# A change to a kernel

A Trainium2 kernel in Tile for eight cores. Each change is traced through the code before it is run; then its result is given, and at the end why.

## The inputs

From the reference program:

~~~python
kernel_name = 'mk_conv_seq_d1_conv_nchw512_3e84c6'
def setup_float32(seed: int = 0):
    np.random.seed(seed)
    _w = jnp.asarray
    def _rec_inputs():
        import jax
        import jax.numpy as jnp
        _gk = jax.random.key(0)
        x = -0.0001732 + 1 * jax.random.normal(jax.random.fold_in(_gk, 1), (4, 512, 48, 48), jnp.float32)
        return x
    x = _rec_inputs()
    def _L0_conv_setup():
        import math
        import jax, jax.numpy as jnp
        import numpy as np
        EPS = 1e-05
        NUM_GROUPS = 32
        def _group_norm(x, scale, bias):
            b, c, h, w = x.shape
            xr = x.reshape(b, NUM_GROUPS, c // NUM_GROUPS, h, w)
            mean = xr.mean(axis=(2, 3, 4), keepdims=True)
            var = xr.var(axis=(2, 3, 4), keepdims=True)
            xn = ((xr - mean) * jax.lax.rsqrt(var + EPS)).reshape(b, c, h, w)
            return xn * scale[None, :, None, None] + bias[None, :, None, None]
        key = jax.random.key(0)
        ks = jax.random.split(key, 4)
        B, C, H, W = (4, 512, 48, 48)
        return {'x': jax.random.normal(ks[0], (B, C, H, W), dtype=jnp.float32), 'gn_scale': jnp.ones((C,), dtype=jnp.float32), 'gn_bias': jnp.zeros((C,), dtype=jnp.float32), 'qkv_w': jax.random.normal(ks[1], (3 * C, C), dtype=jnp.float32) * (1.0 / math.sqrt(C)), 'qkv_b': jnp.zeros((3 * C,), dtype=jnp.float32), 'proj_w': jax.random.normal(ks[2], (C, C), dtype=jnp.float32) * (1.0 / math.sqrt(C)), 'proj_b': jnp.zeros((C,), dtype=jnp.float32), 'num_heads': 8}
    _L0_conv_all = _L0_conv_setup()
    _L0_conv_in = {k: v for k, v in _L0_conv_all.items() if k in ('gn_scale', 'gn_bias', 'qkv_w', 'qkv_b', 'proj_w', 'proj_b', )}
    del _L0_conv_all
    return {
        "x": x,
        "L0_conv_gn_scale": _L0_conv_in["gn_scale"],
        "L0_conv_gn_bias": _L0_conv_in["gn_bias"],
        "L0_conv_qkv_w": _L0_conv_in["qkv_w"],
        "L0_conv_qkv_b": _L0_conv_in["qkv_b"],
        "L0_conv_proj_w": _L0_conv_in["proj_w"],
        "L0_conv_proj_b": _L0_conv_in["proj_b"],
    }
def setup_inputs():
    return {k: jnp.asarray(v).astype(jnp.bfloat16) for k, v in setup_float32(0).items()}
~~~

## The kernel

This version passes the check below.

~~~python
import numpy as np
from concourse import mybir
import concourse.bass as bass
from concourse.libnrt import PhysicalAddress, get_dma_mask_from_physical, logical_to_physical_core_id
from concourse.masks import make_identity
BF = mybir.dt.bfloat16
F16 = mybir.dt.float16
F32 = mybir.dt.float32
I32 = mybir.dt.int32
ACT = mybir.ActivationFunctionType
ALU = mybir.AluOpType
ET = mybir.EngineType
AX = mybir.AxisListType
T = 1152
NT = T // 128
CHUNKS = [(0, 256), (256, 256), (512, 256), (768, 256), (1024, 128)]
VW = 65
KV = T + NT * 2 * VW
SCALE = float(np.float16(1.0 / np.sqrt(np.sqrt(64.0)))) ** 2
GROUP = [list(range(8))]
def input_shard_spec():
    return {"x": (("core_a", "core_b"), None, "hbm", None)}
def _phys(arm, rank):
    lg = arm.logical - arm.logical % 8 + rank
    return logical_to_physical_core_id(lg, arm.node_id_4 & 1, trn_type="TRN2")
def _route(arm, rank, engines=16):
    me, to = arm.pa.phys, _phys(arm, rank)
    free = get_dma_mask_from_physical(me, to)
    mine = [e for e in range(16) if free >> e & 1][:engines]
    pa = PhysicalAddress.from_phys(to)
    return dict(pid=pa.pnc, routing_id=pa.rid, dma_engine_mask=sum(1 << e for e in mine)), len(mine)
def kernel(tc, ins, outs):
    nc = tc.nc
    x_in = ins["x"][0].rearrange("(ct p) h w -> p ct (h w)", p=128)
    gsc, gbi = ins["L0_conv_gn_scale"], ins["L0_conv_gn_bias"]
    qkv_w, qkv_b = ins["L0_conv_qkv_w"], ins["L0_conv_qkv_b"]
    proj_w, proj_b = ins["L0_conv_proj_w"], ins["L0_conv_proj_b"]
    out = outs[0]
    import contextlib
    with contextlib.ExitStack() as es:
        P = lambda name, bufs: es.enter_context(tc.sbuf_pool(name=name, bufs=bufs))
        cst = P("cst", 1)
        wpool = P("wnat", 3)
        ppool = P("pexp", 13)
        npool = P("norm", 2)
        spool = P("small", 1)
        apool = P("aT", 3)
        S_ps = es.enter_context(tc.psum_pool(name="S", bufs=2))
        F_ps = es.enter_context(tc.psum_pool(name="F", bufs=1))
        A_ps = es.enter_context(tc.psum_pool(name="A", bufs=1))
        x_sb = cst.tile([128, 4, T], BF, name="x_sb")
        xn = cst.tile([128, 4, T], BF, name="xn")
        wT = [cst.tile([128, 4, 384], BF, name=f"wT{h}") for h in range(4)]
        pT = cst.tile([128, 4, 512], BF, name="pT")
        q_sb = [cst.tile([128, T], F16, name=f"q{h}") for h in range(4)]
        kv_own = [cst.tile([128, KV], F16, name=f"kvo{h}") for h in range(4)]
        kv_par = [cst.tile([128, KV], F16, name=f"kvp{h}") for h in range(4)]
        SENDS = [(4, w) for _, w in CHUNKS[:4]] + [(2, CHUNKS[4][1])] * 2
        y_sb = {}
        recv = [cst.tile([128, 7, n * w], BF, name=f"recv{g}") for g, (n, w) in enumerate(SENDS)]
        stat = cst.tile([128, 8], F32, name="stat")
        stat_par = cst.tile([128, 8], F32, name="stat_par")
        ident = cst.tile([128, 128], BF, name="ident")
        G = cst.tile([128, 128], F32, name="G")
        vecs = cst.tile([128, 32], F32, name="vecs")
        vb = cst.tile([128, 512], BF, name="vb")
        rows = cst.tile([20, 128], BF, name="rows")
        colf = cst.tile([128, 20], F32, name="colf")
        cc = es.enter_context(tc.collective(
            replica_groups=GROUP, sems=11,
            shared_outs=[stat_par[:]] + [t[:] for t in kv_par] + [t[:] for t in recv]))
        sems = cc.sems
        w_view = qkv_w.rearrange("(s h p) c -> p h s c", s=3, h=4, p=128)
        pw_view = proj_w.rearrange("(o p) c -> p o c", p=128)
        for ct in range(4):
            nc.sync.dma_start(out=x_sb[:, ct, :], in_=x_in[:, ct, :])
        wn = [None] * 4
        def load_w(h):
            wn[h] = wpool.tile([128, 3, 512], BF, name=f"wn{h}", tag="wn")
            if h > 1:
                nc.gpsimd.tensor_copy(wn[h][:, 0, 0:1], stat_par[:, 0:1])
            nc.sync.dma_start(out=wn[h][:], in_=w_view[:, h])
        load_w(0)
        nc.sync.dma_start(out=rows[0:4, :], in_=gsc.rearrange("(c p) -> c p", p=128))
        nc.sync.dma_start(out=rows[4:8, :], in_=gbi.rearrange("(c p) -> c p", p=128))
        nc.sync.dma_start(out=rows[8:16, :], in_=qkv_b[0:1024].rearrange("(c p) -> c p", p=128))
        nc.sync.dma_start(out=rows[16:20, :], in_=proj_b.rearrange("(c p) -> c p", p=128))
        nc.sync.dma_start(out=vb[:], in_=qkv_b[1024:1536].rearrange("(o c) -> o c", o=1).broadcast_to([128, 512]))
        load_w(1)
        pwn = wpool.tile([128, 4, 512], BF, name="pwn", tag="pwn", bufs=1)
        one = spool.tile([128, 1], F32, name="one")
        nc.vector.memset(one[:], 1.0)
        seen = spool.tile([128, 2, 1], F32, name="seen")
        warm = spool.tile([128, 1], F32, name="warm")
        nc.scalar.activation(out=warm[:], in_=one[:], func=ACT.Sqrt)
        make_identity(nc, ident[:])
        nc.gpsimd.memset(G[:], 1.0 / 32.0)
        Gv = G[:].rearrange("p (g c) -> p g c", c=16)
        nc.gpsimd.affine_select(out=Gv, in_=Gv, compare_op=ALU.is_ge, fill=0.0, base=0,
                                pattern=[[-16, 8], [0, 16]], channel_multiplier=1)
        nc.gpsimd.affine_select(out=Gv, in_=Gv, compare_op=ALU.is_ge, fill=0.0, base=15,
                                pattern=[[16, 8], [0, 16]], channel_multiplier=-1)
        for h in range(4):
            ones = kv_own[h][:, T:].rearrange("p (j d) -> p j d", d=VW)[:, :, 64:65]
            nc.gpsimd.memset(ones, 1.0)
        bn = spool.tile([128, 4, 3, 6], F32, name="bn")
        junk = spool.tile([128, T], BF, name="junk")
        acc = spool.tile([128, 2], F32, name="acc")
        sq = spool.tile([128, 4], F32, name="sq")
        st = stat[:].rearrange("p (c k) -> p c k", k=2)
        nc.scalar.activation(out=junk[:], in_=x_sb[:, 1, :], func=ACT.Identity, accum_out=acc[:, 0:1])
        nc.scalar.activation(out=junk[:], in_=x_sb[:, 1, :], func=ACT.Square, accum_out=acc[:, 1:2])
        for ct in (0, 2, 3):
            for c in range(3):
                nc.vector.bn_stats(out=bn[:, ct, c, :], in_=x_sb[:, ct, c * 384:(c + 1) * 384])
            nc.vector.bn_aggr(out=st[:, ct, :], in_=bn[:, ct])
            nc.vector.scalar_tensor_tensor(out=st[:, ct, 1:2], in0=st[:, ct, 0:1], scalar=st[:, ct, 0:1],
                                           in1=st[:, ct, 1:2], op0=ALU.mult, op1=ALU.add)
        nc.gpsimd.tensor_scalar(out=st[:, 1, :], in0=acc[:], scalar1=1.0 / T, scalar2=0.0, op0=ALU.mult, op1=ALU.add)
        def send_pair(dst, src, sem):
            for arm in tc.SwitchCoreId([ET.Pool], n=128):
                r, n = _route(arm, arm.logical % 8 ^ 1)
                assert n == 16
                cc.remote_dma(dst, src, remote_sem=sem, **r)
            cc.wait_inc(sem, 16, acquire=[dst])
        send_pair(stat_par[:], stat[:], sems[0])
        load_w(2)
        load_w(3)
        nc.gpsimd.tensor_copy(pwn[:, 0, 0:1], stat_par[:, 0:1])
        nc.sync.dma_start(out=pwn[:], in_=pw_view)
        def bank_pair(dt=F32, n=512):
            return [F_ps.tile([128, n], dt, name=f"F{b}", tag=f"F{b}")[:] for b in range(2)]
        def s_pair(dt=F32, n=512):
            t = S_ps.tile([128, 2, n], dt, name="S", tag="S")
            return [t[:, b, :] for b in range(2)]
        def normalize(ct, lo, n, eng):
            o, i_ = xn[:, ct, lo:lo + n], x_sb[:, ct, lo:lo + n]
            if eng is nc.scalar:
                nc.scalar.activation(out=o, in_=i_, func=ACT.Identity, scale=ga[:, ct:ct + 1], bias=gb[:, ct:ct + 1])
            else:
                eng.tensor_scalar(out=o, in0=i_, scalar1=ga[:, ct:ct + 1], scalar2=gb[:, ct:ct + 1],
                                  op0=ALU.mult, op1=ALU.add)
        with tc.manual_schedule(engines={ET.PE, ET.Activation}):
            TR = 66.0
            def w_fill(h, copies, pair=bank_pair):
                st = {}
                def tr(k):
                    if k == 0:
                        st["ps"] = pair(BF, 1024)
                    for ct in range(4):
                        o = k % 2 * 512 + ct * 128
                        nc.tensor.transpose(st["ps"][k // 2][:, o:o + 128], wn[h][:, k, ct * 128:(ct + 1) * 128], ident[:])
                    if k == 2:
                        for i, copy in enumerate(copies):
                            copy(wT[h][:, :, i * 128:(i + 1) * 128],
                                 st["ps"][i // 2][:, i % 2 * 512:i % 2 * 512 + 512].rearrange("p (c o) -> p c o", c=4))
                return [(4 * TR + 200, lambda k=k: tr(k)) for k in range(3)]
            def p_fill():
                st = {}
                def tr(ct):
                    if ct == 0:
                        st["ps"] = bank_pair(BF, 1024)
                    for o in range(4):
                        nc.tensor.transpose(st["ps"][ct // 2][:, (ct % 2 * 4 + o) * 128:(ct % 2 * 4 + o + 1) * 128],
                                            pwn[:, o, ct * 128:(ct + 1) * 128], ident[:])
                    if ct % 2:
                        nc.vector.tensor_copy(pT[:, ct - 1:ct + 1, :].rearrange("p c o -> p (c o)"), st["ps"][ct // 2])
                return [(4 * TR + 200, lambda ct=ct: tr(ct)) for ct in range(4)]
            def run(fill):
                for _, fn in fill:
                    fn()
            cps = s_pair(BF, 1024)[0]
            nc.tensor.transpose(cps[:, 0:20], rows[:], ident[0:20, 0:20])
            nc.scalar.copy(colf[:], cps[:, 0:20])
            gam, bet, bqk, pbf = colf[:, 0:4], colf[:, 4:8], colf[:, 8:16], colf[:, 16:20]
            late = []
            run(w_fill(0, [nc.scalar.copy] * 2 + [lambda *a: late.append(a)], s_pair))
            def warm_up(n):
                for _ in range(n):
                    nc.tensor.matmul(wps[0][:, 0:256], lhsT=ident[:], rhs=x_sb[:, 0, 0:256], start=True, stop=True)
            wps = bank_pair()
            warm_up(2)
            gps = A_ps.tile([128, 512], F32, name="av0")
            nc.tensor.matmul(gps[:, 0:8], lhsT=G[:], rhs=stat[:], start=True, stop=False)
            warm_up(1)
            nc.tensor.matmul(gps[:, 0:8], lhsT=G[:], rhs=stat_par[:], start=False, stop=True)
            warm_up(12)
            sm4 = lambda name: spool.tile([128, 4], F32, name=name)
            gm = gps[:, 0:8].rearrange("p (c k) -> p c k", k=2)
            msq, var, sd, rs, ga, mg, nb, gb = map(sm4, ["msq", "var", "sd", "rs", "ga", "mg", "nb", "gb"])
            nc.scalar.activation(out=msq[:], in_=gm[:, :, 0], func=ACT.Square)
            nc.vector.tensor_tensor(out=var[:], in0=gm[:, :, 1], in1=msq[:], op=ALU.subtract)
            nc.vector.tensor_scalar(out=var[:], in0=var[:], scalar1=0.0, scalar2=1e-5, op0=ALU.max, op1=ALU.add)
            nc.scalar.activation(out=sd[:], in_=var[:], func=ACT.Sqrt)
            nc.scalar.activation(out=warm[:], in_=sd[:, 0:1], func=ACT.Exp, scale=-1.0)
            nc.vector.tensor_tensor(out=mg[:], in0=gm[:, :, 0], in1=gam, op=ALU.mult)
            nc.vector.reciprocal(out=rs[:], in_=sd[:])
            nc.vector.tensor_tensor(out=ga[:], in0=rs[:], in1=gam, op=ALU.mult)
            nc.vector.tensor_tensor(out=nb[:], in0=rs[:], in1=mg[:], op=ALU.mult)
            nc.vector.tensor_tensor(out=gb[:], in0=bet, in1=nb[:], op=ALU.subtract)
            for ct in range(4):
                normalize(ct, 0, 256, nc.scalar if ct == 3 else nc.vector)
            for ct in range(4):
                normalize(ct, 512, 640, nc.gpsimd)
            for ct in range(2):
                normalize(ct, 256, 256, nc.vector)
            ROWS = [slice(0, 64), slice(64, 128)]
            paused = set()
            def order(ps):
                with tc.high_priority():
                    nc.vector.tensor_copy(seen[:, 0, :], ps[0][:, 0:1])
                    nc.vector.tensor_copy(seen[:, 1, :], ps[1][:, 0:1])
            def proj_fill(jobs, full=False, act="", pair=bank_pair):
                st = {}
                ops = []
                for flip in range(1 if full else 2):
                    for ct in range(4):
                        for i in range(max(map(len, jobs))):
                            ops.append((ct, flip, i))
                def mm(ct, flip, i):
                    for r in range(2):
                        b = r ^ flip
                        if i >= len(jobs[b]):
                            continue
                        rw, (kind, h, a, n) = slice(0, 128) if full else ROWS[r], jobs[b][i]
                        o = sum(j[3] for j in jobs[b][:i])
                        dst = st["ps"][b][:, o:o + n]
                        if kind == "v":
                            e0 = 256 + (a % 128)
                            lhsT, rhs = xn[rw, ct, a // 128 * 128:a // 128 * 128 + 128], wT[h][rw, ct, e0:e0 + n]
                        else:
                            s0 = 0 if kind == "q" else 128
                            lhsT, rhs = wT[h][rw, ct, s0:s0 + 128], xn[rw, ct, a:a + n]
                        nc.tensor.matmul(dst, lhsT=lhsT, rhs=rhs, start=(ct == 0 and flip == 0 and i == 0),
                                         stop=(ct == 3 and (full or flip == 1)), skip_group_check=True)
                def drain(eng):
                    for b in range(2):
                        o = i = 0
                        while i < len(jobs[b]):
                            kind, h, a, n = jobs[b][i]
                            if kind == "v":
                                m = 1
                                while n == 128 and i + m < len(jobs[b]) and jobs[b][i + m][0] == "v":
                                    m += 1
                                j0, e0, ne = a // 128, a % 128 // 64, n // 64
                                dst = kv_own[h][:, T:].rearrange("p (j e d) -> p j e d", e=2, d=VW)
                                bias = vb[:, h * 128 + a % 128:h * 128 + a % 128 + n]
                                bias = bias.rearrange("p (o e d) -> p o e d", o=1, d=64).broadcast_to([128, m, ne, 64])
                                nc.vector.tensor_tensor(
                                    out=dst[:, j0:j0 + m, e0:e0 + ne, 0:64],
                                    in0=st["ps"][b][:, o:o + m * n].rearrange("p (j e d) -> p j e d", j=m, d=64),
                                    in1=bias, op=ALU.add)
                            else:
                                m = 1
                                si = 0 if kind == "q" else 1
                                dst, src = (q_sb, kv_own)[si][h][:, a:a + n], st["ps"][b][:, o:o + n]
                                bias = bqk[:, si * 4 + h:si * 4 + h + 1]
                                if kind in eng:
                                    nc.scalar.activation(out=dst, in_=src, func=ACT.Identity, bias=bias)
                                else:
                                    nc.vector.tensor_scalar(out=dst, in0=src, scalar1=bias, scalar2=None, op0=ALU.add)
                            o += m * n
                            i += m
                def step(k):
                    if k == 0:
                        st["ps"] = pair()
                    mm(*ops[k])
                    if not full and 2 * (k + 1) == len(ops):
                        order(st["ps"])
                    if k + 1 == len(ops):
                        drain(act)
                def cost(op):
                    ns = [sum(e[3] for e in j) for j in jobs]
                    return 0.0 if op[2] else (sum(ns) if full else max(ns)) * 0.52
                fns = [(cost(ops[k]), lambda k=k: step(k)) for k in range(len(ops))]
                if not full:
                    paused.add(fns[len(ops) // 2 - 1][1])
                return fns
            q = lambda h, a, n: [("q", h, a, n)]
            k_ = lambda h, a, n: [("k", h, a, n)]
            v = lambda h, *js: [("v", h, j * 128, 128) for j in js]
            def send_kv(h):
                send_pair(kv_par[h][:], kv_own[h][:], sems[1 + h])
            units = [(0, c) for c in range(4)] + [(h, c) for h in range(1, 4) for c in range(3)]
            units += [(h, 3) for h in range(1, 4)] + [(h, 4) for h in range(4)]
            unit = {hc: u for u, hc in enumerate(units)}
            P_t, S_t, AV, aT, an_t = {}, {}, {}, {}, {}
            def steps_of(u):
                w = CHUNKS[units[u][1]][1]
                n = 512 // w
                return [(u, list(range(j, min(j + n, 18)))) for j in range(0, 18, n)]
            def kt(h, j):
                t = kv_own[h] if j < NT else kv_par[h]
                return t[:, j % NT * 128:(j % NT + 1) * 128]
            def vt(h, j):
                t = kv_own[h] if j < NT else kv_par[h]
                return t[:, T:].rearrange("p (j e d) -> p j e d", e=2, d=VW)[:, j % NT]
            def QK(st_):
                u, js = st_
                h, c = units[u]
                lo, w = CHUNKS[c]
                s_t = S_t[u, js[0]] = S_ps.tile([128, 2, 512], F32, name="S", tag="S")
                for i, j in enumerate(js):
                    k = kt(h, j)
                    for e, rw in enumerate(ROWS):
                        nc.tensor.matmul(s_t[:, e, i * w:(i + 1) * w], lhsT=k[rw], rhs=q_sb[h][rw, lo:lo + w],
                                         start=True, stop=True, skip_group_check=True)
            def EXP(st_):
                u, js = st_
                n = len(js) * CHUNKS[units[u][1]][1]
                p = P_t[u, js[0]] = ppool.tile([128, 2, 512], BF, name="P")
                nc.scalar.activation(out=p[:, :, 0:n], in_=S_t.pop((u, js[0]))[:, :, 0:n], func=ACT.Exp, scale=SCALE)
            def AVM(st_):
                u, js = st_
                h, c = units[u]
                w = CHUNKS[c][1]
                nt = w // 128
                if js[0] == 0:
                    AV[u] = [A_ps.tile([128, 512], F32, name=f"av{r}") for r in range(2)]
                p = P_t.pop((u, js[0]))
                for i, j in enumerate(js):
                    v = vt(h, j)
                    for e in range(2):
                        for t in range(nt):
                            n = e * nt + t
                            o = i * w + t * 128
                            for r, rw in enumerate(ROWS):
                                nc.tensor.matmul(AV[u][r][:, n * VW:(n + 1) * VW], lhsT=p[rw, e, o:o + 128],
                                                 rhs=v[rw, e, :], start=(j == 0 and n == 0), stop=(j == 17),
                                                 skip_group_check=True)
                if js[-1] == 17:
                    with tc.high_priority():
                        norm(u)
            def norm(u):
                nt = CHUNKS[units[u][1]][1] // 128
                n = 2 * nt
                a0, a1 = AV.pop(u)
                tmp = npool.tile([128, 4 * VW], F32, name="tmp")
                nc.vector.tensor_copy(tmp[:, 0:n * VW], a1[:, 0:n * VW])
                sm = npool.tile([128, 4, VW], F32, name="sm")
                nc.vector.tensor_tensor(out=sm[:, 0:n].rearrange("p n d -> p (n d)"), in0=a0[:, 0:n * VW],
                                        in1=tmp[:, 0:n * VW], op=ALU.add)
                rec = npool.tile([128, 4, 1], F32, name="rec")
                nc.vector.reciprocal(out=rec[:, 0:n], in_=sm[:, 0:n, 64:65])
                an = an_t[u] = npool.tile([128, 2, 2, 64], BF, name="an", bufs=4)
                nc.vector.tensor_tensor(out=an[:, 0:nt].rearrange("p t e d -> p e t d"),
                                        in0=sm[:, 0:n, 0:64].rearrange("p (e t) d -> p e t d", e=2),
                                        in1=rec[:, 0:n].rearrange("p (e t) o -> p e t o", e=2).broadcast_to([128, 2, nt, 64]),
                                        op=ALU.mult)
            def a_fill(hcs, s=False):
                def go():
                    ps = s_pair(BF, 1024)[0] if s else F_ps.tile([128, 1024], BF, name="F0", tag="F0")[:]
                    o = 0
                    for h, c in hcs:
                        w = CHUNKS[c][1]
                        if c not in aT:
                            aT[c] = apool.tile([128, 4, 256], BF, name=f"aT{c % 4}", bufs=1)
                        an = an_t.pop(unit[h, c])
                        for t in range(w // 128):
                            nc.tensor.transpose(ps[:, o + t * 128:o + (t + 1) * 128],
                                                an[:, t].rearrange("p e d -> p (e d)"), ident[:])
                        o += w
                    o = 0
                    for h, c in hcs:
                        w = CHUNKS[c][1]
                        nc.vector.tensor_copy(aT[c][:, h, 0:w], ps[:, o:o + w])
                        o += w
                return [(200 + TR * sum(CHUNKS[c][1] // 128 for _, c in hcs), go)]
            lst = {}
            def last_fill(hs):
                c = len(CHUNKS) - 1
                lo, w = CHUNKS[c]
                def go():
                    if 0 in hs:
                        lst["ps"] = bank_pair()
                        for oc in range(4):
                            nc.tensor.matmul(lst["ps"][oc % 2][:, oc // 2 * w:(oc // 2 + 1) * w], lhsT=ident[:],
                                             rhs=x_sb[:, oc, lo:lo + w], start=oc < 2, stop=False, skip_group_check=True)
                    for oc in range(4):
                        for h in hs:
                            nc.tensor.matmul(lst["ps"][oc % 2][:, oc // 2 * w:(oc // 2 + 1) * w],
                                             lhsT=pT[:, h, oc * 128:(oc + 1) * 128], rhs=aT[c][:, h, 0:w],
                                             start=False, stop=h == 3, skip_group_check=True)
                    if 3 in hs:
                        for g in (4, 5):
                            y_sb[g] = apool.tile([128, 2, w], BF, name=f"y{g}", bufs=1)
                        for oc in range(4):
                            o, i = y_sb[c + oc // 2][:, oc % 2, :], lst["ps"][oc % 2][:, oc // 2 * w:(oc // 2 + 1) * w]
                            if oc % 2:
                                nc.scalar.activation(out=o, in_=i, func=ACT.Identity, bias=pbf[:, oc:oc + 1])
                            else:
                                nc.vector.tensor_scalar(out=o, in0=i, scalar1=pbf[:, oc:oc + 1], scalar2=None, op0=ALU.add)
                return [(200 + (4 * len(hs) + (4 if 0 in hs else 0)) * TR, go)]
            def o_fill(c, ocs, full=False):
                lo, w = CHUNKS[c]
                st = {}
                if c not in y_sb:
                    y_sb[c] = apool.tile([128, 4, w], BF, name=f"y{c % 2}", bufs=1)
                ops = [(h, flip, i) for flip in range(1 if full else 2) for h in range(4) for i in range(len(ocs) // 2)]
                def step(k):
                    h, flip, i = ops[k]
                    if k == 0:
                        st["ps"] = bank_pair()
                    for r in range(2):
                        b, rw = r ^ flip, slice(0, 128) if full else ROWS[r]
                        oc = ocs[2 * i + b]
                        nc.tensor.matmul(st["ps"][b][:, i * w:(i + 1) * w], lhsT=pT[rw, h, oc * 128:(oc + 1) * 128],
                                         rhs=aT[c][rw, h, 0:w], start=(h == 0 and flip == 0 and i == 0),
                                         stop=(h == 3 and (full or flip == 1)), skip_group_check=True)
                    if not full and 2 * (k + 1) == len(ops):
                        order(st["ps"])
                    if k + 1 == len(ops):
                        for i in range(len(ocs)):
                            nc.vector.scalar_tensor_tensor(
                                out=y_sb[c][:, ocs[i], :], in0=st["ps"][i % 2][:, i // 2 * w:(i // 2 + 1) * w],
                                scalar=pbf[:, ocs[i]:ocs[i] + 1], in1=x_sb[:, ocs[i], lo:lo + w],
                                op0=ALU.add, op1=ALU.add)
                fns = [(w * 0.52, lambda k=k: step(k)) for k in range(len(ops))]
                paused.add(fns[len(ops) // 2 - 1][1])
                return fns
            def gather(g):
                c, ocs = (g, range(4)) if g < 4 else (4, range(2 * g - 8, 2 * g - 6))
                lo, w = CHUNKS[c]
                sem = sems[5 + g]
                for arm in tc.SwitchCoreId([ET.Pool, ET.SP], n=512):
                    rank = arm.logical % 8
                    if rank == 0:
                        total = 0
                        for r in range(1, 8):
                            total += bin(get_dma_mask_from_physical(_phys(arm, r), arm.pa.phys)).count("1")
                        cc.wait_inc(sem, total, acquire=[recv[g][:]])
                        for r in range(8):
                            o = out[r // 2].rearrange("(oc p) h w -> p oc (h w)", p=128)
                            o = o[:, ocs[0]:ocs[-1] + 1, r % 2 * T + lo: r % 2 * T + lo + w]
                            src = y_sb[g][:] if r == 0 else recv[g][:, r - 1, :].rearrange("p (oc w) -> p oc w", w=w)
                            nc.sync.dma_start(out=o, in_=src)
                    else:
                        rt, n = _route(arm, 0)
                        cc.remote_dma(recv[g][:, rank - 1, :], y_sb[g][:].rearrange("p o w -> p (o w)"),
                                      remote_sem=sem, **rt)
            OWN = 3
            allsteps = [steps_of(u) for u in range(len(units))]
            seq = [allsteps[u][i] for i in range(4) for u in range(OWN)]
            for u in range(OWN):
                seq += allsteps[u][4:]
            for u in range(OWN, len(units)):
                seq += allsteps[u]
            avseq = [s_ for u in range(len(units)) for s_ in allsteps[u]]
            pos = {(s_[0], s_[1][0]): i for i, s_ in enumerate(seq)}
            n = len(seq)
            last = {u: max(i for i, s_ in enumerate(seq) if s_[0] == u) for u in range(len(units))}
            end = {units[u]: last[u] for u in last}
            queue = []
            def at(step, pieces):
                queue.append((step, pieces))
            call = lambda fn, *a: [(0, lambda: fn(*a))]
            def a_pair():
                return [A_ps.tile([128, 512], F32, name=f"av{b}")[:] for b in range(2)]
            at(0, proj_fill([k_(0, 512, 256), k_(0, 768, 256)], True, pair=a_pair))
            at(0, proj_fill([v(0, 0, 1, 2, 3), v(0, 4, 5, 6, 7)], True))
            at(0, proj_fill([k_(0, 1024, 128), v(0, 8)], True, pair=a_pair))
            at(0, call(send_kv, 0))
            at(0, proj_fill([q(0, 768, 256), []], True))
            at(end[0, 3] + 4, a_fill([(0, c) for c in range(4)]))
            for h in range(1, 3):
                at(end[h, 2] + 4, a_fill([(h, c) for c in range(3)]))
            for h in range(1, 4):
                at(0, w_fill(h, [nc.vector.tensor_copy] * 3))
                at(0, proj_fill([q(h, 0, 512), k_(h, 0, 512)]))
                at(0, proj_fill([v(h, 0, 1, 2, 3), v(h, 4, 5, 6, 7)]))
                at(0, proj_fill([k_(h, 512, 512), q(h, 512, 256) + k_(h, 1024, 128) + v(h, 8)]))
                at(0, call(send_kv, h))
            at(0, p_fill())
            at(0, proj_fill([q(0, 1024, 128) + q(1, 768, 384), q(2, 768, 384)]))
            at(0, proj_fill([q(3, 768, 256), q(3, 1024, 128)], True))
            for c in range(3):
                t = end[3, c] + 4
                at(t, a_fill([(3, c)]))
                at(t, o_fill(c, [0, 1]))
                at(t, o_fill(c, [2, 3]))
                at(t, call(gather, c))
            at(end[2, 3] + 4, a_fill([(1, 3), (2, 3)]))
            t = end[3, 3] + 3
            at(t, a_fill([(3, 3)]))
            at(t, o_fill(3, [0, 1]))
            at(t, o_fill(3, [2, 3]))
            at(t, call(gather, 3))
            at(end[1, 4] + 4, a_fill([(0, 4), (1, 4)]))
            at(end[2, 4] + 3, a_fill([(2, 4)]))
            at(end[2, 4] + 3, last_fill(range(3)))
            state = {"ops": [], "t": 0, "credit": 0.0}
            def pump(g, budget):
                state["credit"] = min(state["credit"], 350.0) + budget
                while True:
                    if not state["ops"]:
                        nxt = next((e for e in queue if e[0] <= g), None)
                        if nxt is None or (sum(c for c, _ in nxt[1]) and g < state["t"]):
                            return
                        queue.remove(nxt)
                        state["ops"] = list(nxt[1])
                    cost, fn = state["ops"][0]
                    if cost and state["credit"] <= 0:
                        return
                    state["busy"] = state.get("busy", 0) + cost
                    fn()
                    state["credit"] -= cost
                    state["ops"].pop(0)
                    if fn in paused:
                        paused.discard(fn)
                        return
                    if not state["ops"]:
                        if state.pop("busy"):
                            state["t"] = g + (3 if g > 6 else 0)
            run(proj_fill([q(0, 0, 256), k_(0, 0, 256)], True, act="q"))
            nc.scalar.copy(*late[0])
            for ct in range(2, 4):
                normalize(ct, 256, 256, nc.vector)
            run(proj_fill([q(0, 256, 256), k_(0, 256, 256)], True, pair=s_pair))
            QK(seq[0])
            run(proj_fill([q(0, 512, 256), []], True))
            QK(seq[1])
            ai = hold = 0
            for g in range(n):
                EXP(seq[g])
                if g + 2 < n:
                    QK(seq[g + 2])
                budget = 1060.0 if g < 4 else 650.0
                for _ in range(2 if g > 4 else 0):
                    if ai < n and g >= hold and pos[avseq[ai][0], avseq[ai][1][0]] <= g - 1:
                        AVM(avseq[ai])
                        if avseq[ai][1][-1] == 17:
                            hold = g + 2
                        ai += 1
                        budget -= 264.0
                pump(g, budget)
            while ai < n:
                AVM(avseq[ai])
                ai += 1
            g = n + 10
            while queue or state["ops"]:
                pump(g, 10.0 ** 6)
                g += 10
            run(a_fill([(3, 4)], True))
            run(last_fill([3]))
            gather(4)
            gather(5)
~~~

## The check

Each version is built for the chip and then run in the instruction-level simulator with its race detector on. The run must end, and the outputs must be finite and agree with the reference within bounds. A version can fail by a data race, a semaphore race, a deadlock, NaN or inf, wrong values, a read of memory that it has not written, or a refusal by the build. The simulator fills memory that was never written with NaN and refuses most reads of bytes that still belong to an earlier tile. Tile gives a tile its slot at its first write; tiles of one tag take their slots in the order in which the code first writes them, while other ready work may be reordered; a deadlock over slots is found when the kernel is built.

## Change 1, to the kernel above

~~~diff
--- before.py
+++ after.py
@@ -66,6 +66,8 @@
         vb = cst.tile([128, 512], BF, name="vb")
         rows = cst.tile([20, 128], BF, name="rows")
         colf = cst.tile([128, 20], F32, name="colf")
+        recs = cst.tile([128, 5, 4, 4], F32, name="recs")
+        flags = [cst.tile([1, 1], I32, name=f"flag{i}") for i in range(3)]
         cc = es.enter_context(tc.collective(
             replica_groups=GROUP, sems=11,
             shared_outs=[stat_par[:]] + [t[:] for t in kv_par] + [t[:] for t in recv]))
@@ -88,6 +90,8 @@
         nc.sync.dma_start(out=vb[:], in_=qkv_b[1024:1536].rearrange("(o c) -> o c", o=1).broadcast_to([128, 512]))
         load_w(1)
         pwn = wpool.tile([128, 4, 512], BF, name="pwn", tag="pwn", bufs=1)
+        oneb = spool.tile([128, 1], BF, name="oneb")
+        nc.vector.memset(oneb[:], 1.0)
         one = spool.tile([128, 1], F32, name="one")
         nc.vector.memset(one[:], 1.0)
         seen = spool.tile([128, 2, 1], F32, name="seen")
@@ -340,7 +344,8 @@
                 sm = npool.tile([128, 4, VW], F32, name="sm")
                 nc.vector.tensor_tensor(out=sm[:, 0:n].rearrange("p n d -> p (n d)"), in0=a0[:, 0:n * VW],
                                         in1=tmp[:, 0:n * VW], op=ALU.add)
-                rec = npool.tile([128, 4, 1], F32, name="rec")
+                h, c = units[u]
+                rec = recs[:, c, h, :].rearrange("p (n o) -> p n o", o=1)
                 nc.vector.reciprocal(out=rec[:, 0:n], in_=sm[:, 0:n, 64:65])
                 an = an_t[u] = npool.tile([128, 2, 2, 64], BF, name="an", bufs=4)
                 nc.vector.tensor_tensor(out=an[:, 0:nt].rearrange("p t e d -> p e t d"),
@@ -366,6 +371,79 @@
                         nc.vector.tensor_copy(aT[c][:, h, 0:w], ps[:, o:o + w])
                         o += w
                 return [(200 + TR * sum(CHUNKS[c][1] // 128 for _, c in hcs), go)]
+            def flag_fill(i, cs):
+                def go():
+                    n = 2 * CHUNKS[cs[0]][1] // 128
+                    r = recs[:, cs[0]:cs[-1] + 1, :, 0:n]
+                    mm = npool.tile([128, 2], F32, name="mm")
+                    nc.vector.tensor_reduce(out=mm[:, 0:1], in_=r, op=ALU.max, axis=AX.XYZ)
+                    nc.vector.tensor_reduce(out=mm[:, 1:2], in_=r, op=ALU.min, axis=AX.XYZ)
+                    bad = npool.tile([128, 2], BF, name="bad")
+                    nc.vector.tensor_scalar(out=bad[:, 0:1], in0=mm[:, 0:1], scalar1=1e18, scalar2=None, op0=ALU.is_gt)
+                    nc.vector.scalar_tensor_tensor(out=bad[:, 1:2], in0=mm[:, 1:2], scalar=1e-30, in1=bad[:, 0:1],
+                                                   op0=ALU.is_lt, op1=ALU.add)
+                    ps = F_ps.tile([128, 512], F32, name="F0", tag="F0") if i < 2 else S_ps.tile(
+                        [128, 2, 512], F32, name="S", tag="S")[:, 0, :]
+                    nc.tensor.matmul(ps[0:1, 0:1], lhsT=bad[:, 1:2], rhs=oneb[:], start=True, stop=True)
+                    nc.vector.tensor_copy(flags[i][:], ps[0:1, 0:1])
+                return [(300, go)]
+            def slow_softmax(c):
+                lo, w = CHUNKS[c]
+                pieces = [(kv, a, min(512, T - a)) for kv in (kv_own, kv_par) for a in range(0, T, 512)]
+                flat = [wn[i][:].rearrange("p s c -> p (s c)") for i in range(1, 4)]
+                def row(transposed, j):
+                    if j < 12:
+                        return flat[2 * transposed][:, j * 128:j * 128 + 128]
+                    j += 6 * transposed - 12
+                    return flat[1][:, j * 128:j * 128 + 128]
+                for h in range(4):
+                    for t in range(w // 128):
+                        q0 = lo + t * 128
+                        an = npool.tile([128, 2, 64], BF, name="an_s")
+                        for e, rw in enumerate(ROWS):
+                            def scores(i):
+                                kv, a, n = pieces[i]
+                                ps = F_ps.tile([128, 512], F32, name=f"F{i % 2}", tag=f"F{i % 2}")
+                                nc.tensor.matmul(ps[:, 0:n], lhsT=q_sb[h][rw, q0:q0 + 128], rhs=kv[h][rw, a:a + n],
+                                                 start=True, stop=True)
+                                return ps[:, 0:n]
+                            top = npool.tile([128, 8], F32, name="top")
+                            for i in range(6):
+                                nc.vector.tensor_reduce(out=top[:, i:i + 1], in_=scores(i), op=ALU.max, axis=AX.X)
+                            nc.vector.tensor_reduce(out=top[:, 6:7], in_=top[:, 0:6], op=ALU.max, axis=AX.X)
+                            nc.vector.tensor_scalar(out=top[:, 7:8], in0=top[:, 6:7], scalar1=-SCALE, scalar2=None,
+                                                    op0=ALU.mult)
+                            for i in range(6):
+                                sc = scores(i)
+                                kv, a, n = pieces[i]
+                                for j in range(n // 128):
+                                    g = (i // 3) * NT + a // 128 + j
+                                    nc.scalar.activation(out=row(0, g), in_=sc[:, j * 128:j * 128 + 128], func=ACT.Exp,
+                                                         scale=SCALE, bias=top[:, 7:8])
+                            for b in range(3):
+                                ps = F_ps.tile([128, 1024], BF, name="F0", tag="F0")
+                                for j in range(6):
+                                    nc.tensor.transpose(ps[:, j * 128:j * 128 + 128], row(0, 6 * b + j), ident[:])
+                                to = flat[2][:, b * 768:b * 768 + 768] if b < 2 else flat[1][:, 768:1536]
+                                nc.vector.tensor_copy(to, ps[:, 0:768])
+                            ps = F_ps.tile([128, 512], F32, name="F1", tag="F1")
+                            for j in range(18):
+                                nc.tensor.matmul(ps[:, 0:VW], lhsT=row(1, j), rhs=vt(h, j)[:, e, :],
+                                                 start=j == 0, stop=j == 17)
+                            nc.vector.reciprocal(out=top[:, 0:1], in_=ps[:, 64:65])
+                            nc.vector.tensor_scalar(out=an[:, e, :], in0=ps[:, 0:64], scalar1=top[:, 0:1], scalar2=None,
+                                                    op0=ALU.mult)
+                        ps = F_ps.tile([128, 1024], BF, name="F0", tag="F0")
+                        nc.tensor.transpose(ps[:, 0:128], an[:].rearrange("p e d -> p (e d)"), ident[:])
+                        nc.vector.tensor_copy(aT[c][:, h, t * 128:t * 128 + 128], ps[:, 0:128])
+            def guard(i, cs):
+                bad = nc.values_load(flags[i][:], engines=[ET.PE, ET.Activation, ET.DVE],
+                                     skip_runtime_bounds_check_because="only compared with zero")
+                with tc.If(bad != 0):
+                    for c in cs:
+                        slow_softmax(c)
+                    if cs[-1] == 4:
+                        run(last_fill(range(4)))
             lst = {}
             def last_fill(hs):
                 c = len(CHUNKS) - 1
@@ -382,7 +460,7 @@
                                              lhsT=pT[:, h, oc * 128:(oc + 1) * 128], rhs=aT[c][:, h, 0:w],
                                              start=False, stop=h == 3, skip_group_check=True)
                     if 3 in hs:
-                        for g in (4, 5):
+                        for g in (4, 5) if 4 not in y_sb else ():
                             y_sb[g] = apool.tile([128, 2, w], BF, name=f"y{g}", bufs=1)
                         for oc in range(4):
                             o, i = y_sb[c + oc // 2][:, oc % 2, :], lst["ps"][oc % 2][:, oc // 2 * w:(oc // 2 + 1) * w]
@@ -474,17 +552,22 @@
             at(0, proj_fill([q(0, 1024, 128) + q(1, 768, 384), q(2, 768, 384)]))
             at(0, proj_fill([q(3, 768, 256), q(3, 1024, 128)], True))
             for c in range(3):
-                t = end[3, c] + 4
-                at(t, a_fill([(3, c)]))
-                at(t, o_fill(c, [0, 1]))
-                at(t, o_fill(c, [2, 3]))
-                at(t, call(gather, c))
+                at(end[3, c] + 4, a_fill([(3, c)]))
+            t = end[3, 2] + 4
+            at(t, flag_fill(0, [0, 1, 2]))
+            at(t + 3, call(guard, 0, [0, 1, 2]))
+            for c in range(3):
+                at(t + 3, o_fill(c, [0, 1]))
+                at(t + 3, o_fill(c, [2, 3]))
+                at(t + 3, call(gather, c))
             at(end[2, 3] + 4, a_fill([(1, 3), (2, 3)]))
             t = end[3, 3] + 3
             at(t, a_fill([(3, 3)]))
-            at(t, o_fill(3, [0, 1]))
-            at(t, o_fill(3, [2, 3]))
-            at(t, call(gather, 3))
+            at(t, flag_fill(1, [3]))
+            at(t + 3, call(guard, 1, [3]))
+            at(t + 3, o_fill(3, [0, 1]))
+            at(t + 3, o_fill(3, [2, 3]))
+            at(t + 3, call(gather, 3))
             at(end[1, 4] + 4, a_fill([(0, 4), (1, 4)]))
             at(end[2, 4] + 3, a_fill([(2, 4)]))
             at(end[2, 4] + 3, last_fill(range(3)))
@@ -542,5 +625,7 @@
                 g += 10
             run(a_fill([(3, 4)], True))
             run(last_fill([3]))
+            run(flag_fill(2, [4]))
+            guard(2, [4])
             gather(4)
             gather(5)
~~~

### Trace

1. Hunks in order.
 - New `cst` tiles `recs` [128,5,4,4] F32 and `flags`, three [1,1] I32.
 - New `oneb` [128,1] BF, memset to 1.
 - `norm`: `rec` becomes a slice of `recs`; the npool tag `rec` disappears.
 - New `flag_fill` (npool `mm`, `bad`; PSUM F0 or S), `slow_softmax` (npool `an_s`, `top`; PSUM F0/F1; scratch in `wn[1..3]`; writes `aT`) and `guard` (`values_load`, `tc.If`).
 - `last_fill` allocates y4/y5 only once.
 - Queue: the output projections of chunks 0 to 2 all move behind flag 0 and guard 0; chunk 3 goes behind flag 1.
 - Tail: flag 2 and guard 2 before the last gathers.

2. Space in bytes per partition.
 - `cst`: 9216 + 9216 + 12288 + 4096 + 9216 + 8*4644 + 64512, plus 2320 of small tiles, gives 148016.
 - wnat 9216 + 4096 = 13312; pexp 13*2048 = 26624; old npool 2080 + 2080 + 32 + 2048 = 6240; small about 2760; aT pool 8192 + 4096 + 1024 = 13312.
 - The old total is 210264. Added: 332 in `cst`, 2 for `oneb`, and 16 + 8 + 512 + 64 in npool, less 32 for `rec`. That gives 211166.
 - Rounding every slot to 32 bytes leads to about 211940. The Trainium skill's SBUF page gives roughly 208 KiB usable, 212992. It fits with about 1 KiB left.
 - PSUM stays at S 4 + F 2 + av 2 = 8 banks; the flag tiles reuse tags F0 and S.

3. Is `recs` fully written before `flag_fill` reads it? `norm(u)` writes `recs[:, c, h, 0:n]` with n = 4 for w = 256 and n = 2 for w = 128. Flag 0 reads c 0..2, all four heads, 0:4; its last writer is `norm` of (3,2), which precedes `a_fill([(3, 2)])`, itself earlier in the queue. Flag 1 reads c = 3, last writer (3,3), same ordering. Flag 2 reads `recs[:, 4:5, :, 0:2]`, after the closing AVM loop. The unwritten 2:4 of chunk 4 is not read.

4. Operand legality in `flag_fill`. The reduces run on VectorE along free axes, SBUF to F32. `bad` takes both compare results in BF. The matmul has K = 128, M = 1, N = 1, both operands BF, fp32 PSUM output. `tensor_copy` converts PSUM F32 to SBUF I32. `bad[:, 0:1]` is written before it is read as in1. `scalar_tensor_tensor` has two SBUF inputs, both starting at partition 0. Nothing illegal here.

5. Which way does the branch go? The scores are 64-term dots of about unit variables scaled by 1/8, and 2304 exponentials sum to thousands. `rec` is near 1e-4 to 1e-3, inside 1e-30..1e18. Every `bad` is 0, so the sum is 0 and `bad != 0` is false. The fast result is kept.

6. The body must still build. `flat` is [128,1536]; `row(0, 17)` is `flat[1]` at 640..768, `row(1, 12)` is `flat[1]` at 768, and `row(1, 17)` ends at 1536, so they are disjoint. Transposes use 768 BF columns, 1536 bytes, within one bank. Pieces are 512, 512, 128 over the K part. `vt(h, j)[:, e, :]` is [128,65]. `wn[3]` took the slot of `wn[0]`; `wn[1..3]` are the last three of the tag, so no later tile claims their bytes. Only PE, Activation and DVE instructions appear, matching the engines of `values_load`.

7. Does the guard sit while an F tile is open? `pump` takes a new entry only when `state["ops"]` is empty, so the previous fill has drained its F banks. At guard 2, flag 2 uses S and F is drained by `last_fill([3])`. Inside, `scores` alternates F0 and F1, each read before the next same-tag write. No cycle appears.

8. Can the delayed queue starve the `an` slots (bufs=4)? With E = end[3,2], the next norms are (1,3), (2,3), (3,3), (0,4), (1,4). The fifth needs the (1,3) slot, freed by `a_fill([(1, 3), (2, 3)])`, which is listed behind all six `o_fill` entries. If it is issued after `norm` of (1,4), PE and DVE wait on each other. The unit ends are E+9, E+18, E+27, E+32, E+37, so the last AVM of (1,4) falls at g = E+38.

9. Pump by hand. `a_fill(3,2)` at E+4 sets t = E+7; flag 0 runs at E+7, guard 0 follows with zero cost, t = E+10. One `o_fill` costs 8*133. A usual budget is 650 - 264 = 386 plus carried 350: four ops, the pause, then four ops on the next step, t three later. Starts are E+10, 14, 18, 22, 26, 30. The sixth meets a double AVM (budget 122): 472 goes to -60, then 326 allows three ops, then the last at E+32. Gather 2 follows, and the a_fill runs at E+35, three steps before E+38. Entries before E+4 are lighter than before, because the projections of chunks 0 and 1 left that stretch.

10. The remaining `an` tiles. `a_fill(3,3)` runs about E+38. The sixth, (2,4) near E+43, needs (2,3); the seventh, (3,4) near E+48, needs (3,3). Both are freed by then, and the last four, all of chunk 4, exactly fill four slots until the tail consumes them.

11. Slots of `aT0` and y. `aT[4]` shares `aT0`; its first write is in `a_fill([(0, 4), (1, 4)])`, later in the list than `o_fill(0)`. y0 for chunk 2 waits for gather 0's reads, issued before `o_fill(2)`. On rank 0 that includes the other cores' chunk 0 sends, which wait for nothing from a later step of rank 0. No cycle.

12. Guard 2 and the tail: `last_fill(range(4))` inside the If rewrites the existing y4/y5 through new F tiles, and both gathers follow it.

13. Forecast: no certain fault was found. The riskiest access is the fifth `an` write, closed by the a_fill at E+35 against E+38; next come the tight space and the If inside the manual schedule. A pass is expected, with some doubt on slots.

Verdict before the run: it passes the check (chance of passing: 70 in 100).

### Result

The version passed the check.

## Why change 1 passed

A near version deadlocked:

~~~text
concourse.bass_interp.DeadlockException: Deadlock detected!
Tile P_4606 (needed by I-4583, BassTileConditionalBlock from kernel.py::440) is waiting for a slot of tag 'P' (without tag= or offset=, a tile's tag is its name) of pool 'pexp' (bufs=13); only 1 of that tag's slots is held (by P_4546), but this control-flow block can't start until as many are free as its body uses.
If the tiles on a line above must be live at the same time, raise bufs= for their tag or give some of them another tag.
Core 0, ins I-9577, InstActivation from kernel.py::316 deadlocked waiting for instruction I-4583, BassTileConditionalBlock from kernel.py::440 to start in instruction I-9577
[cut]
~~~

From that version to this one:

~~~diff
--- before.py
+++ after.py
@@ -391,4 +391,10 @@
                 lo, w = CHUNKS[c]
                 pieces = [(kv, a, min(512, T - a)) for kv in (kv_own, kv_par) for a in range(0, T, 512)]
+                flat = [wn[i][:].rearrange("p s c -> p (s c)") for i in range(1, 4)]
+                def row(transposed, j):
+                    if j < 12:
+                        return flat[2 * transposed][:, j * 128:j * 128 + 128]
+                    j += 6 * transposed - 12
+                    return flat[1][:, j * 128:j * 128 + 128]
                 for h in range(4):
                     for t in range(w // 128):
@@ -408,7 +414,4 @@
                             nc.vector.tensor_scalar(out=top[:, 7:8], in0=top[:, 6:7], scalar1=-SCALE, scalar2=None,
                                                     op0=ALU.mult)
-                            pr = [ppool.tile([128, 2, 512], BF, name="P") for _ in range(3)]
-                            pt = [ppool.tile([128, 2, 512], BF, name="P") for _ in range(3)]
-                            row = lambda ts, j: ts[j // 8][:, j % 8 // 4, j % 4 * 128:j % 4 * 128 + 128]
                             for i in range(6):
                                 sc = scores(i)
@@ -416,16 +419,15 @@
                                 for j in range(n // 128):
                                     g = (i // 3) * NT + a // 128 + j
-                                    nc.scalar.activation(out=row(pr, g), in_=sc[:, j * 128:j * 128 + 128], func=ACT.Exp,
+                                    nc.scalar.activation(out=row(0, g), in_=sc[:, j * 128:j * 128 + 128], func=ACT.Exp,
                                                          scale=SCALE, bias=top[:, 7:8])
                             for b in range(3):
-                                m = min(8, 18 - 8 * b)
                                 ps = F_ps.tile([128, 1024], BF, name="F0", tag="F0")
-                                for j in range(m):
-                                    nc.tensor.transpose(ps[:, j * 128:j * 128 + 128], row(pr, 8 * b + j), ident[:])
-                                nc.vector.tensor_copy(pt[b][:].rearrange("p a n -> p (a n)")[:, 0:m * 128],
-                                                      ps[:, 0:m * 128])
+                                for j in range(6):
+                                    nc.tensor.transpose(ps[:, j * 128:j * 128 + 128], row(0, 6 * b + j), ident[:])
+                                to = flat[2][:, b * 768:b * 768 + 768] if b < 2 else flat[1][:, 768:1536]
+                                nc.vector.tensor_copy(to, ps[:, 0:768])
                             ps = F_ps.tile([128, 512], F32, name="F1", tag="F1")
                             for j in range(18):
-                                nc.tensor.matmul(ps[:, 0:VW], lhsT=row(pt, j), rhs=vt(h, j)[:, e, :],
+                                nc.tensor.matmul(ps[:, 0:VW], lhsT=row(1, j), rhs=vt(h, j)[:, e, :],
                                                  start=j == 0, stop=j == 17)
                             nc.vector.reciprocal(out=top[:, 0:1], in_=ps[:, 64:65])
~~~

The place most likely to break is `with tc.If(bad != 0):` inside the manual schedule for PE and Activation. The deciding rule comes from the message: a control-flow block "can't start until as many are free as its body uses".

In the near version the body took `pr` and `pt`, six `ppool` tiles named "P" per pass, repeated over heads, tiles and `e`. The message says that with 13 buffers and one held (P_4546) the block still could not start. Twelve free slots were too few, so it wanted all 13. `EXP` also allocates "P" and `AVM` releases it one or more steps later. Outside the block only `EXP` takes "P" tiles. At guards 0 and 1, `EXP(seq[g])` is written before `pump` issues the guard, and `AVM` takes that step at g + 1 at the earliest, so one such tile is held across the block. The `AVM` that frees it stands behind the block in PE's manual order, and the block waits for its slot. I-9577 (InstActivation) is queued behind the block.

This version has `flat = [wn[i][:].rearrange("p s c -> p (s c)") for i in range(1, 4)]` and `row(0, g)`, `row(1, j)`. The probabilities and their transposes live in `wn[1..3]`, already allocated and no longer needed once `w_fill` has run for heads 1 to 3. The body now first-writes only `F0`/`F1`, which the preceding fills have drained, and `an_s` and `top`, which nothing outside the block uses. With false flags the branch does not run in this check, so its arithmetic is not run.

On a chip. No chip run of this version is shown, and a pass in the simulator leaves that open.

The trace in hindsight. The forecast was right, but the decisive rule was only half met. Step 6 found the key fact, that `wn[1..3]` supply scratch and no later tile claims their bytes. Step 7 tested only F tiles and never asked what the block must have free before starting; step 13 therefore ranked the fifth `an` write as riskiest, not the slots of the block.

Step 11 is false where it says y0's release "includes the other cores' chunk 0 sends". Only `recv[g]` is in `acquire=`; this wait executes nothing by itself, and y0's local reader is the `r == 0` copy.

Step 8 overstates its danger. An `a_fill` written just after `norm` of (1,4) would make that `an` write wait, but it would not by itself make PE wait: `tmp` and `sm` read the av tiles before the `an` write, and the transposes need nothing from it. A cycle also needs PE work ahead of the `a_fill` that depends on the blocked write.

Recounted and sound: 211166 bytes, E+9 to E+37, the a_fill at E+35. The result settles the space and slot doubts, not the branch's values.

To carry over. When a conditional block is put inside a manually ordered stream, list every pool tag its body first-writes and check that the tiles of that tag held across the block by work issued after it leave as many slots free as the body uses. Scratch that was allocated earlier and is no longer needed avoids the demand.
